# A change to a kernel

A Trainium2 kernel in raw Bass. Each change is traced through the code before it is run; then its result is given, and at the end why.

## The inputs

From the reference program:

~~~python
kernel_name = 'mk_decoder_postln_d1_seqx_r8_e9cbe8'
~~~

The reference program's inputs, by name, type and shape:

~~~text
x: float32 [8, 128, 128]
ctx_1024: float32 [8, 128, 128]
L0_attn_qkv_w: float32 [384, 128]
L0_attn_qkv_b: float32 [384]
L0_attn_proj_w: float32 [128, 128]
L0_attn_proj_b: float32 [128]
L0_attn_rel_emb: float32 [16, 199, 8]
L0_xattn_wq: float32 [128, 128]
L0_xattn_wk: float32 [128, 128]
L0_xattn_wv: float32 [128, 128]
L0_xattn_wo: float32 [128, 128]
L0_ffn_router_w: float32 [64, 128]
L0_ffn_correction_bias: float32 [64]
L0_ffn_up_w: float32 [64, 128, 64]
L0_ffn_down_w: float32 [64, 64, 128]
L0_ffn_shared_up_w: float32 [128, 256]
L0_ffn_shared_down_w: float32 [256, 128]
~~~

## The kernel

This version passes the check below. Parts that the changes do not touch are left out, as marked.

~~~python
from contextlib import ExitStack
import concourse.bass as bass
from concourse import mybir
F32 = mybir.dt.float32
BF16 = mybir.dt.bfloat16
F16 = mybir.dt.float16
F32R = mybir.dt.float32r
ALU = mybir.AluOpType
ACT = mybir.ActivationFunctionType
AX = mybir.AxisListType
NB, L, D = 8, 128, 128
H, HD = 16, 8
NG, GH = 4, 4
MAX_REL = 100
NREL = 2 * MAX_REL - 1
REL0 = L - MAX_REL
NEG = 1.0e8
CAUSAL = -1.0e30
SCALE = float(HD) ** -0.5
EPS = 1e-5
E, TOPK, EG, TOPG = 64, 8, 8, 4
ES = E // EG
IM = 64
NPAIR = E // 2
NSH = 2
ROUTE_SCALE = 2.5
LO = 4096.0
HB = 4
HT = HB * L
NV = HD + 1
NU = NB * NG
STAGES = 2 * NU
LT = 1
LV = LT + 1
M = LV + NG + 1
MOE0 = STAGES + LV
CH = NPAIR + NSH
LD = 4
STEPS = MOE0 + 2 * CH + LD
R = LD + 1
PARTS = 8
BACK, TURN, PROJ, TOKENS, USE = 0, 2, 4, 8, 10
NORM = 7
BATCHES = [(range(0, 2), 1), (range(2, 4), 2), (range(4, 8), 0.5)]
ROUTE0 = [NG * (NB + seqs[-1]) + M + USE + 2 for seqs, _ in BATCHES]
CT = [ROUTE0[1] + 5, ROUTE0[2] + 17]
BS, BX, BP, BO, BM, BN = (0, 1), 2, (3, 4), 5, 6, 7
PREP_BANKS = [0, 1, 2, 3, 4, 6, 7]
TASKS = (["w_self", "x0", "q0", "x1", "q1", "rel", "k0", "k1", "v0", "v1", "w_cross", "ctx0", "ctx1"]
         + [f"bias{n}" for n in range(L // 4)]
         + ["kc0", "kc1", "vc0", "vc1", "w_router"])
def by_vector(task):
    if task.startswith("bias"):
        i = 4 * int(task[4:])
        return i < REL0 or i >= MAX_REL
    return task in ("w_self", "rel", "k0", "k1", "v0", "v1")
def out_count(task, vector):
    return sum(by_vector(t) == vector for t in TASKS[:TASKS.index(task) + 1])
def piece(n):
    size = 2 * E * IM // NB
    return n // (NB // 2), slice(n % (NB // 2) * size, (n % (NB // 2) + 1) * size)
def high_by_vector(k):
    return k % 2 == 0
def rest_by_pool(k):
    return k < CH and k % 3 > 0
def count(which, k, value=True):
    return sum(which(n) == value for n in range(k + 1))
def probs_by_vector(U):
    return U < NU and U % 2 == 0
def probs_copied(U):
    v = probs_by_vector(U)
    return v, sum(probs_by_vector(n) == v for n in range(U + 1))
def decoder_layer(nc, x, ctx_in, qkv_w, qkv_b, proj_w, proj_b, rel_emb, wq, wk, wv, wo,
                  router_w, corr, up_w, down_w, sh_up, sh_down, out):
    with ExitStack() as ctx:
        def sb(name, shape, dt=F32):
            return ctx.enter_context(nc.sbuf_tensor(name, shape, dt))
        def sem(name):
            return ctx.enter_context(nc.semaphore(name))
        ps = [ctx.enter_context(nc.psum_tensor(f"bank{n}", [128, 512], F32)) for n in range(8)]
        with ExitStack() as first:
            def sb1(name, shape, dt=F32):
                return first.enter_context(nc.sbuf_tensor(name, shape, dt))
            pos = sb1("pos", [128, H * NB, L])
            k_t = sb1("k_t", [128, NB * L])
            ctx_t = sb1("ctx_t", [128, NB * L])
            w_raw = sb1("w_raw", [128, 4, D])
            wc_raw = sb1("wc_raw", [128, 4, D])
            spread = sb1("spread", [128, 2 * 32 * 128])
        q_spread = spread[:, :].rearrange("p (r i n) -> p r i n", r=2, i=32)
        experts = spread[:, :].rearrange("p (w n) -> p w n", w=2)
        w_hi = sb("w_hi", [128, 2, E * IM], F32R)
        w_lo = sb("w_lo", [128, 2, E * IM], F32R)
        x2_hi = sb("x2_hi", [128, NB * L], F32R)
        x2_lo = sb("x2_lo", [128, NB * L], F32R)
        sh_hi = sb("sh_hi", [128, 2, NSH * 128], F32R)
        sh_lo = sb("sh_lo", [128, 2, NSH * 128], F32R)
        relu_sb = sb("relu_sb", [128, HT])
        sq = sb("sq", [128, 2, HT])
        unit = sb("unit", [128, 3, HT])
        unit_hi = sb("unit_hi", [128, R, HT], F32R)
        unit_lo = sb("unit_lo", [128, R, HT], F32R)
        ident = sb("ident", [128, 128])
        identb = sb("identb", [128, 128], BF16)
        ident_h = sb("ident_h", [128, 128], F16)
        head_mask = sb("head_mask", [128, H])
        slot_mask = sb("slot_mask", [128, GH])
        group_mask = sb("group_mask", [128, NG])
        rel_mask = sb("rel_mask", [128, L])
        causal = sb("causal", [128, L], BF16)
# ... lines 111 to 122 left out
        rw_t = sb("rw_t", [128, E])
        rel_t = sb("rel_t", [128, 2 * L])
        x_t = sb("x_t", [128, NB * L])
        q_t = sb("q_t", [128, NB * L])
        kc_t = sb("kc_t", [128, NB * L])
        v_aug = sb("v_aug", [128, 2, NB, H, NV])
        k_bd = sb("k_bd", [128, 2, GH, L])
        q_bd = sb("q_bd", [128, 2, NG, L])
        qc_t = q_t
        probs = sb("probs", [128, 3, 512])
        probs_t = sb("probs_t", [128, 3, 512])
        neg_max = sb("neg_max", [128, 4, GH])
        o_t = sb("o_t", [128, 2, 512])
        rden = sb("rden", [128, 2, H])
# ... lines 137 to 171 left out
        y_stats = sb("y_stats", [128, HB, 6])
        y_mom = sb("y_mom", [128, HB, 2])
        y_ln = sb("y_ln", [128, HB])
        y_rstd = sb("y_rstd", [128, HB])
        y_out = ctx_tok
        loads = ["x", "w", "w2", "rel", "rel2", "qkvb", "vb", "pb", "ctx", "c0", "c1", "c2", "c3", "rw", "corr",
                 "sup", "sdn", "up", "down"]
        ld = {n: sem(f"ld_{n}") for n in loads}
        ident_made = sem("ident_made")
        masks_made = sem("masks_made")
        consts_made = sem("consts_made")
        pads_made = sem("pads_made")
        xb_made = sem("xb_made")
        pool_chain = sem("pool_chain")
        w_high = sem("w_high")
        lo_ready_p = sem("lo_ready_p")
        qk_ready = sem("qk_ready")
        task_done = sem("task_done")
# ... lines 190 to 198 left out
        ct_ready = sem("ct_ready")
        h_ready = sem("h_ready")
        c_ready = sem("c_ready")
        down_done = sem("down_done")
        y_ready = sem("y_ready")
        yback_ready = sem("yback_ready")
        bank_zero = sem("bank_zero")
        out_v = sem("out_v")
        groups_made = sem("groups_made")
        spread_ready = sem("spread_ready")
        v_chain = sem("v_chain")
        max_ready = sem("max_ready")
        pt_out_v = sem("pt_out_v")
# ... lines 212 to 219 left out
        w_split = sem("w_split")
# ... lines 221 to 223 left out
        out_a = sem("out_a")
# ... lines 225 to 231 left out
        qc_out = sem("qc_out")
# ... lines 233 to 241 left out
        def bank_of(task):
            return ps[PREP_BANKS[TASKS.index(task) % len(PREP_BANKS)]]
        def wait_high(eng, k):
            v = high_by_vector(k)
            eng.wait_ge(hi_ready_v if v else hi_ready_a, count(high_by_vector, k, v))
        def wait_rest(eng, k):
            p = rest_by_pool(k)
            eng.wait_ge(lo_ready_p if p else lo_ready_v, count(rest_by_pool, k, p))
        @block.sync
        def _(sp):
            sp.dma_start(x_tok[:, :, :], x.rearrange("b i d -> i b d")).then_inc(ld["x"], 16)
            sp.dma_start(w_raw[:, 0:3, :], qkv_w.rearrange("(c r) d -> r c d", r=128)).then_inc(ld["w"], 16)
            sp.dma_start(w_raw[:, 3, :], proj_w).then_inc(ld["w2"], 16)
            sp.dma_start(qkvb_col[:, :], qkv_b.rearrange("(c r) -> r c", r=128),
                         allow_slow_non_contiguous=True).then_inc(ld["qkvb"], 16)
            rel_v = rel_emb.rearrange("h m d -> m h d")
            sp.dma_start(rel_raw[:, 0, :].rearrange("m (h d) -> m h d", h=H), rel_v[0:128]).then_inc(ld["rel"], 16)
            sp.dma_start(rel_raw[0:NREL - 128, 1, :].rearrange("m (h d) -> m h d", h=H),
                         rel_v[128:NREL]).then_inc(ld["rel2"], 16)
            sp.dma_start(ctx_tok[:, :, :], ctx_in.rearrange("b i d -> i b d")).then_inc(ld["ctx"], 16)
            sp.dma_start(vb_row[:, :], qkv_b[2 * D:3 * D].partition_broadcast(128)).then_inc(ld["vb"], 16)
            for n, w in enumerate((wq, wk, wv, wo)):
                sp.dma_start(wc_raw[:, n, :], w).then_inc(ld[f"c{n}"], 16)
            sp.dma_start(pb_row[:, :], proj_b.partition_broadcast(128)).then_inc(ld["pb"], 16)
            sp.dma_start(rw_raw[:, :], router_w).then_inc(ld["rw"], 16)
            sp.dma_start(corr_row[:, :], corr.partition_broadcast(128)).then_inc(ld["corr"], 16)
            sp.dma_start(shared[:, 0, :], sh_up).then_inc(ld["sup"], 16)
            sp.dma_start(shared[:, 1, :].rearrange("p (c d) -> p c d", c=NSH), sh_down.rearrange("(c i) d -> i c d", c=NSH)).then_inc(ld["sdn"], 16)
            sp.wait_ge(task_done, TASKS.index(f"bias{L // 4 - 1}") + 1)
            sp.dma_start(experts[:, 0, :].rearrange("p (e i) -> p e i", e=E), up_w.rearrange("e d i -> d e i")).then_inc(ld["up"], 16)
            sp.dma_start(experts[:, 1, :].rearrange("p (c d) -> p c d", c=NPAIR), down_w.rearrange("(c e) i d -> (e i) c d", e=2)).then_inc(ld["down"], 16)
            for f in range(2):
                sp.wait_ge(y_done, f + 1)
                sp.dma_start(out[f * HB:(f + 1) * HB].rearrange("b i d -> i b d"),
                             y_out[:, f * HB:(f + 1) * HB, :]).then_inc(stored, 16)
            sp.wait_ge(stored, 32)
        @block.gpsimd
        def _(pool):
            chain = [0]
            def link(ins):
                chain[0] += 1
                ins.then_inc(pool_chain, 1)
                pool.wait_ge(pool_chain, chain[0])
            link(nc.gpsimd.memset(ident[:, :], 0.0))
            link(nc.gpsimd.affine_select(out=ident[:, :], in_=ident[:, :], compare_op=ALU.not_equal, fill=1.0,
                                         base=0, pattern=[[-1, 128]], channel_multiplier=1))
            nc.gpsimd.tensor_copy(identb[:, :], ident[:, :]).then_inc(ident_made, 1)
            nc.gpsimd.tensor_copy(ident_h[:, :], ident[:, :]).then_inc(pads_made, 1)
            link(nc.gpsimd.memset(head_mask[:, :], 1.0))
            link(nc.gpsimd.affine_select(out=head_mask[:, :], in_=head_mask[:, :], compare_op=ALU.is_ge, fill=0.0,
# ... lines 292 to 294 left out
            nc.gpsimd.memset(rel_t[:, :], 0.0).then_inc(pads_made, 1)
            nc.gpsimd.memset(v_aug[:, :, :, :, HD:NV], 1.0).then_inc(pads_made, 1)
            link(nc.gpsimd.memset(rel_mask[:, :], 0.0))
            link(nc.gpsimd.affine_select(out=rel_mask[:, :], in_=rel_mask[:, :], compare_op=ALU.is_ge, fill=-NEG,
# ... lines 299 to 302 left out
            nc.gpsimd.affine_select(out=causal[:, :], in_=causal[:, :], compare_op=ALU.is_ge, fill=CAUSAL,
                                    base=0, pattern=[[-1, L]], channel_multiplier=1).then_inc(consts_made, 1)
            nc.gpsimd.memset(eps_col[:, :], EPS).then_inc(consts_made, 1)
            nc.gpsimd.memset(gscore[:, :, 8:16], -3.0e38).then_inc(consts_made, 1)
            nc.gpsimd.memset(glist[:, :, TOPG:8], -3.0e38).then_inc(consts_made, 1)
            pool.wait_ge(ld["x"], 16)
            pool.wait_ge(ld["pb"], 16)
            pool.wait_ge(task_done, TASKS.index("x1") + 1)
            nc.gpsimd.tensor_tensor(x_tok[:, :, :], x_tok[:, :, :],
                                    pb_row[:, :].unsqueeze(1).broadcast_to([128, NB, D]), ALU.add).then_inc(xb_made, 1)
            for B in range(2 * NB):
                b, r = B % NB, B % 2
                if B >= 2:
                    pool.wait_ge(scores_ready, 4 * (B - 1))
                if B == 0:
                    pool.wait_ge(groups_made, 2)
                    pool.wait_ge(out_v, out_count("k1", True))
                    pool.wait_ge(out_a, out_count("q1", False))
                if B == NB:
                    pool.wait_ge(out_a, out_count("kc1", False))
                keys = (k_t if B < NB else kc_t)[:, b * L:(b + 1) * L]
                nc.gpsimd.tensor_tensor(k_bd[:, r], keys.unsqueeze(1).broadcast_to([128, GH, L]),
                                        slot_mask[:, :].unsqueeze(2).broadcast_to([128, GH, L]),
                                        ALU.mult).then_inc(qk_ready, 1)
                if B >= NB:
                    pool.wait_ge(qc_out, b + 1)
                queries = (q_t if B < NB else qc_t)[:, b * L:(b + 1) * L]
                nc.gpsimd.tensor_tensor(q_bd[:, r], queries.unsqueeze(1).broadcast_to([128, NG, L]),
                                        group_mask[:, :].unsqueeze(2).broadcast_to([128, NG, L]),
                                        ALU.mult).then_inc(qk_ready, 1)
                if B >= NB:
                    if b == 0:
                        pool.wait_ge(scores_ready, NU)
                        pool.wait_ge(ld["sup"], 16)
                        pool.wait_ge(ld["sdn"], 16)
                        pool.wait_ge(ld["up"], 16)
                        nc.gpsimd.tensor_copy(sh_hi[:, :, :], shared[:, :, :])
                    if b == NB // 2:
                        pool.wait_ge(ld["down"], 16)
                    way, cols = piece(b)
                    nc.gpsimd.tensor_copy(w_hi[:, way, cols], experts[:, way, cols]).then_inc(w_high, 1)
                if B == 1:
                    link(nc.gpsimd.memset(select[:, :, :, :], 0.0))
                    link(nc.gpsimd.affine_select(out=select[:, :, :, :], in_=select[:, :, :, :],
                                                 compare_op=ALU.not_equal, fill=1.0, base=0,
                                                 pattern=[[-2, NPAIR], [-1, 2], [0, IM]], channel_multiplier=1))
                    nc.gpsimd.affine_select(out=select[:, :, :, :], in_=select[:, :, :, :],
# ... lines 350 to 352 left out
            for k in range(2 * CH):
                if rest_by_pool(k):
                    wait_high(pool, k)
                    if k >= R:
                        pool.wait_ge(down_done, k - R + 1)
                    nc.gpsimd.tensor_tensor(unit_lo[:, k % R], unit[:, k % 3], unit_hi[:, k % R],
                                            ALU.subtract).then_inc(lo_ready_p, 1)
        @block.tensor
        def _(pe):
            def start(task):
                n = TASKS.index(task)
                if n >= len(PREP_BANKS):
                    before = TASKS[n - len(PREP_BANKS)]
                    v = by_vector(before)
                    pe.wait_ge(out_v if v else out_a, out_count(before, v))
            def transposes(task, blocks, rows=128):
                start(task)
                for n, src in enumerate(blocks):
                    cols = src.shape[0]
                    last = nc.tensor.transpose(bank_of(task)[:, n * 128:n * 128 + cols], src, ident[0:cols, 0:cols])
                last.then_inc(task_done, 1)
            def project(task, w, src, half):
                start(task)
                nc.tensor.matmul(bank_of(task)[:, :], w, src[:, half * HT:(half + 1) * HT],
                                 start=True, stop=True).then_inc(task_done, 1)
            def values(task, w, src, half):
                start(task)
                for n in range(HB):
                    b = half * HB + n
                    last = nc.tensor.matmul(bank_of(task)[:, n * D:(n + 1) * D], src[:, b * L:(b + 1) * L], w,
                                            start=True, stop=True)
                last.then_inc(task_done, 1)
# ... lines 385 to 410 left out
            for n in range(L // 4):
# ... lines 412 to 414 left out
                for m in range(4):
                    i = 4 * n + m
                    last = nc.tensor.matmul(bank_of(f"bias{n}")[:, m * 128:(m + 1) * 128],
                                            rel_t[:, L - 1 - i:2 * L - 1 - i], q_spread[:, i // 32 % 2, i % 32, :],
                                            start=True, stop=True)
                last.then_inc(task_done, 1)
            pe.wait_ge(out_a, out_count("ctx1", False))
            project("kc0", wc_t[:, 1, :], ctx_t, 0)
            project("kc1", wc_t[:, 1, :], ctx_t, 1)
# ... lines 424 to 426 left out
            transposes("w_router", [rw_raw[:, :]])
            pe.wait_ge(out_v, sum(by_vector(t) for t in TASKS))
            pe.wait_ge(out_a, sum(not by_vector(t) for t in TASKS))
            pe.wait_ge(bank_zero, 1)
            pe.wait_ge(consts_made, 1)
            pe.wait_ge(pads_made, 3)
            def scores(U):
                B, g = U // NG, U % NG
                b, r, bank = B % NB, B % 2, ps[BS[U % 2]]
                if U >= 2:
                    pe.wait_ge(exp_done, U - 1)
                if g == 0:
                    pe.wait_ge(qk_ready, 2 * (B + 1))
                keys = k_bd[:, r].rearrange("p h j -> p (h j)")
                if U < NU:
                    for h4 in range(GH):
                        row = (g * GH + h4) * NB + b
                        nc.tensor.matmul(bank[:, h4 * L:(h4 + 1) * L], pos[:, row, :], ident[:, :],
                                         start=(h4 == 0), stop=False, is_transpose=True, skip_group_check=True)
                    last = nc.tensor.matmul(bank[:, :], q_bd[:, r, g, :], keys, start=False, stop=True,
                                            skip_group_check=True)
                else:
                    nc.tensor.matmul(bank[:, :].rearrange("p (h j) -> p h j", h=GH), identb[:, :],
                                     causal[:, :].unsqueeze(1).broadcast_to([128, GH, L]), start=True, stop=False)
                    last = nc.tensor.matmul(bank[:, :], q_bd[:, r, g, :], keys, start=False, stop=True)
                last.then_inc(scores_ready, 1)
            def wait_probs(U):
                v, n = probs_copied(U)
                pe.wait_ge(pt_out_v if v else pt_out_a, n)
            def transpose_probs(U):
                pe.wait_ge(exp_done, U + 1)
                if U >= 2:
                    wait_probs(U - 2)
                for h4 in range(GH):
                    last = nc.tensor.transpose(ps[BP[U % 2]][:, h4 * L:(h4 + 1) * L],
                                               probs[:, U % 3, h4 * L:(h4 + 1) * L], ident[:, :])
                last.then_inc(probst_ready, 1)
            def values_of(U):
                B, g = U // NG, U % NG
                wait_probs(U)
                if g == 0 and B >= 1:
                    pe.wait_ge(ot_out, B)
                for h4 in range(GH):
                    last = nc.tensor.matmul(ps[BO][32 * h4:32 * h4 + NV, g * L:(g + 1) * L],
                                            v_aug[:, B // NB, B % NB, g * GH + h4, :],
                                            probs_t[:, U % 3, h4 * L:(h4 + 1) * L], start=True, stop=True)
                last.then_inc(pv_done, 1)
            def back(B):
                pe.wait_ge(ot_out, B + 1)
                if B >= 1:
                    pe.wait_ge(on_ready, B)
                for g in range(NG):
                    last = nc.tensor.transpose(ps[BM][:, g * 128:(g + 1) * 128], o_t[:, B % 2, g * 128:(g + 1) * 128],
                                               ident[:, :])
                last.then_inc(back_ready, 1)
            def turn_outputs(B):
                pe.wait_ge(on_ready, B + 1)
                if B >= 2:
                    pe.wait_ge(xt_out, B - 1)
                if NG * B + M + TURN > CT[0]:
                    pe.wait_ge(ct_out, 1)
                nc.tensor.transpose(ps[BN][:, 0:128], o_norm[:, B % 2, :], ident[:, :]).then_inc(ont_ready, 1)
            def read_tokens(B):
                pe.wait_ge(qc_out, B + 1) if B < NB else pe.wait_ge(logit_exp, B - NB + 1)
            def output_projection(B):
                pe.wait_ge(ont_out, B + 1)
                if B >= 1:
                    pe.wait_ge(mom_ready, B)
                if B >= 2:
                    read_tokens(B - 2)
                w = w_t[:, 3, :] if B < NB else wc_t[:, 3, :]
                nc.tensor.matmul(ps[BX][:, 0:D], on_t[:, B % 2, :], w, start=True, stop=True)\
                    .then_inc(proj_ready, 1)
            def turn_tokens(B):
                pe.wait_ge(x_norm, B + 1)
                src = (x1_tok if B < NB else x2_tok)[:, B % NB, :]
                pe.wait_ge(ont_out, min(B + 2, 2 * NB))
                if NG * B + M + TOKENS > CT[0]:
                    pe.wait_ge(ct_out, 1)
                nc.tensor.transpose(ps[BN][:, 0:D], src, ident[:, :]).then_inc(xt_ready, 1)
            def use_tokens(B):
                b = B % NB
                pe.wait_ge(xt_out, B + 1)
                pe.wait_ge(mom_ready, min(B + 2, 2 * NB))
                if B == 2 * NB - 1:
                    read_tokens(B - 1)
                if B < NB:
                    nc.tensor.matmul(ps[BX][:, 0:L], wc_t[:, 0, :], x1_t[:, b % 2, :], start=True, stop=True)\
                        .then_inc(q_ready, 1)
                else:
                    nc.tensor.matmul(ps[BX][:, 0:E], x2_t[:, b * L:(b + 1) * L], rw_t[:, :],
                                     start=True, stop=True).then_inc(logit_ready, 1)
            def turn_weights(f):
                pe.wait_ge(comb_ready, f + 2)
                pe.wait_ge(ont_out, min((CT[f] - M - TURN) // NG + 1, 2 * NB))
                pe.wait_ge(xt_out, min((CT[f] - M - TOKENS) // NG + 1, 2 * NB))
                for n in range(HB):
                    last = nc.tensor.transpose(ps[BN][:, n * 64:(n + 1) * 64].bitcast(F16),
                                               comb_split[:, n, :, :].rearrange("p s e -> p (s e)"), ident_h[:, :])
                last.then_inc(ct_ready, 1)
            def product(bank, w, act, first, last):
                for n, (a, b) in enumerate(((0, 0), (1, 0), (0, 1))):
                    ins = nc.tensor.matmul(bank, w[a], act[b], start=(first and n == 0), stop=(last and n == 2))
                return ins
            def expert_up(k):
                f, c = k // CH, k % CH - NSH
                if k >= 2:
                    pe.wait_ge(relu_ready, k - 1)
                if c == -NSH:
                    pe.wait_ge(x2_split, (f + 1) * HB)
                if k == 0:
                    pe.wait_ge(w_split, NB)
                    pe.wait_ge(exp_done, STAGES)
                if c >= 0:
                    w = [t[:, 0, c * 128:(c + 1) * 128] for t in (w_hi, w_lo)]
                else:
                    w = [t[:, 0, (c + NSH) * 128:(c + NSH + 1) * 128] for t in (sh_hi, sh_lo)]
                product(ps[BS[k % 2]][:, :], w, [t[:, f * HT:(f + 1) * HT] for t in (x2_hi, x2_lo)],
                        True, True).then_inc(h_ready, 1)
            def spread_weights(k):
                f, c = k // CH, k % CH - NSH
# ... lines 548 to 572 left out
            def turn_y(f):
                pe.wait_ge(y_out_t, f + 1)
                if f == 0:
                    pe.wait_ge(on_ready, 2 * NB)
                else:
                    pe.wait_ge(ymom_ready, 1)
                for n in range(HB):
                    last = nc.tensor.transpose(ps[BM][:, n * D:(n + 1) * D], y_t[:, n * L:(n + 1) * L], ident[:, :])
                last.then_inc(yback_ready, 1)
# ... lines 582 to 604 left out
        def _(act):
            chain = [0]
            def link(ins):
                chain[0] += 1
                ins.then_inc(a_chain, 1)
                act.wait_ge(a_chain, chain[0])
            act.preload_act_table_set("natural_log_exp_and_others")
            def done(task):
                act.wait_ge(task_done, TASKS.index(task) + 1)
                return bank_of(task)[:, :]
# ... lines 615 to 633 left out
            def exps(U):
                act.wait_ge(max_ready, U + 1)
                if U >= 3:
                    act.wait_ge(probst_ready, U - 2)
                for h4 in range(GH):
                    last = nc.scalar.activation(probs[:, U % 3, h4 * L:(h4 + 1) * L],
                                                ps[BS[U % 2]][:, h4 * L:(h4 + 1) * L], ACT.Exp,
                                                bias=neg_max[:, U % 4, h4:h4 + 1])
                last.then_inc(exp_done, 1)
            def probs_out(U):
                act.wait_ge(probst_ready, U + 1)
                if U >= 3:
                    act.wait_ge(pv_done, U - 2)
                nc.scalar.copy(probs_t[:, U % 3, :], ps[BP[U % 2]][:, :]).then_inc(pt_out_a, 1)
            def outputs_out(B):
                act.wait_ge(pv_done, NG * (B + 1))
                if B >= 2:
                    act.wait_ge(back_ready, B - 1)
                nc.scalar.copy(o_t[:, B % 2, :], ps[BO][:, :]).then_inc(ot_out, 1)
            def turned_out(B):
                act.wait_ge(ont_ready, B + 1)
                if B >= 2:
                    act.wait_ge(proj_ready, B - 1)
                nc.scalar.copy(on_t[:, B % 2, :], ps[BN][:, 0:128]).then_inc(ont_out, 1)
            def deviation(B):
                act.wait_ge(mom_ready, B + 1)
                link(nc.scalar.activation(ln_var[:, B % 2], moments[:, B % 2, 1:2], ACT.Ln, bias=eps_col[:, :]))
                nc.scalar.activation(rstd[:, B % 2], ln_var[:, B % 2], ACT.Exp, scale=-0.5).then_inc(rstd_ready, 1)
            def tokens_out(B):
                act.wait_ge(xt_ready, B + 1)
                b = B % NB
                if 2 <= B < NB:
                    act.wait_ge(q_ready, B - 1)
                if B == NB:
                    act.wait_ge(task_done, len(TASKS))
                dst = x1_t[:, b % 2, :] if B < NB else x2_t[:, b * L:(b + 1) * L]
                if B >= NB:
                    nc.scalar.copy(x2_hi[:, b * L:(b + 1) * L], ps[BN][:, 0:D])
                nc.scalar.copy(dst, ps[BN][:, 0:D]).then_inc(xt_out, 1)
            def queries_out(B):
                b = B % NB
                if B < NB:
                    act.wait_ge(q_ready, b + 1)
                    act.wait_ge(qk_ready, 2 * (b + 1))
                    nc.scalar.copy(qc_t[:, b * L:(b + 1) * L], ps[BX][:, 0:L]).then_inc(qc_out, 1)
                else:
                    act.wait_ge(logit_ready, b + 1)
                    if b in (HB, HB + 2):
                        act.wait_ge(exp_read, (b - HB) // 2 + 1)
                    nc.scalar.activation(r_exp[:, b % HB, :], ps[BX][:, 0:E], ACT.Exp, scale=-1.0)\
                        .then_inc(logit_exp, 1)
            def weights_out(f):
                act.wait_ge(ct_ready, f + 1)
                nc.scalar.copy(comb_t[:, f * HT:(f + 1) * HT], ps[BN][:, 0:HT // 2].bitcast(F16)).then_inc(ct_out, 1)
            def squares(k):
                act.wait_ge(h_ready, k + 1)
                if k == 0:
                    act.wait_ge(w_split, NB)
                else:
                    act.wait_ge(sq_ready, k)
                nc.scalar.activation(relu_sb[:, :], ps[BS[k % 2]][:, :], ACT.Relu).then_inc(relu_ready, 1)
                if k >= 2:
                    act.wait_ge(unit_ready, k - 1)
                act.wait_ge(relu_ready, k + 1)
                nc.scalar.activation(sq[:, k % 2], relu_sb[:, :], ACT.Square).then_inc(sq_ready, 1)
            def unit_high(k):
                act.wait_ge(unit_ready, k + 1)
                if k >= R:
                    act.wait_ge(down_done, k - R + 1)
                nc.scalar.copy(unit_hi[:, k % R], unit[:, k % 3]).then_inc(hi_ready_a, 1)
            def y_copy(f):
                act.wait_ge(down_done, (f + 1) * CH)
                if f == 1:
                    act.wait_ge(yback_ready, 1)
                nc.scalar.copy(y_t[:, :], ps[(BO, BN)[f]][:, :]).then_inc(y_out_t, 1)
            def y_deviation(f):
                act.wait_ge(ymom_ready, f + 1)
                link(nc.scalar.activation(y_ln[:, :], y_mom[:, :, 1], ACT.Ln, bias=eps_col[:, :]))
                nc.scalar.activation(y_rstd[:, :], y_ln[:, :], ACT.Exp, scale=-0.5).then_inc(yrstd_ready, 1)
# ... lines 713 to 737 left out
        def _(dve):
            chain = [0]
            def link(ins):
                chain[0] += 1
                ins.then_inc(v_chain, 1)
                dve.wait_ge(v_chain, chain[0])
            def done(task):
                dve.wait_ge(task_done, TASKS.index(task) + 1)
                return bank_of(task)[:, :]
# ... lines 747 to 750 left out
            nc.vector.tensor_reduce(group_mask[:, :], head_mask[:, :].rearrange("p (g h) -> p g h", g=NG),
                                    AX.X, ALU.add).then_inc(groups_made, 1)
            nc.vector.tensor_copy(w_t[:, :, :].rearrange("p c d -> p (c d)"), done("w_self")).then_inc(out_v, 1)
            dve.wait_ge(pads_made, 2)
            nc.vector.tensor_copy(rel_t[:, REL0:REL0 + NREL], done("rel")[:, 0:NREL]).then_inc(out_v, 1)
            def spread_queries(c):
                if c >= 2:
                    dve.wait_ge(task_done, TASKS.index(f"bias{8 * (c - 1) - 1}") + 1)
                src = q_t[:, 32 * NB * c:32 * NB * (c + 1)].rearrange("p (i b) -> p i b", b=NB)
                for h in range(H):
                    last = nc.vector.tensor_scalar(q_spread[:, c % 2, :, h * NB:(h + 1) * NB], src,
                                                   head_mask[:, h:h + 1], None, ALU.mult)
                last.then_inc(spread_ready, 1)
            def keys_out(half):
                nc.vector.tensor_scalar(k_t[:, half * HT:(half + 1) * HT], done(f"k{half}"), qkvb_col[:, 1:2], SCALE,
                                        ALU.add, ALU.mult).then_inc(out_v, 1)
            def values_out(half):
                nc.vector.tensor_tensor(v_aug[:, 0, half * HB:(half + 1) * HB, :, 0:HD],
                                        done(f"v{half}").rearrange("p (b h d) -> p b h d", b=HB, h=H),
                                        vb_row[:, :].rearrange("p (h d) -> p h d", h=H).unsqueeze(1)
                                        .broadcast_to([128, HB, H, HD]), ALU.add).then_inc(out_v, 1)
            def bias_out(n):
                nc.vector.tensor_tensor(pos[:, :, 4 * n:4 * n + 4], done(f"bias{n}").rearrange("p (i r) -> p r i", i=4),
                                        rel_mask[:, 4 * n:4 * n + 4].unsqueeze(1).broadcast_to([128, H * NB, 4]),
                                        ALU.add).then_inc(out_v, 1)
            dve.wait_ge(out_a, out_count("q0", False))
            spread_queries(0)
            dve.wait_ge(ld["qkvb"], 16)
# ... lines 779 to 784 left out
            dve.wait_ge(masks_made, 2)
            for n in range(L // 4):
                if n == 7:
                    dve.wait_ge(out_a, out_count("q1", False))
                if n in (7, 16):
                    spread_queries(2 + (n > 8))
                if by_vector(f"bias{n}"):
                    bias_out(n)
            def maxima(U):
                dve.wait_ge(scores_ready, U + 1)
                if U >= 4:
                    dve.wait_ge(exp_done, U - 3)
                nc.vector.tensor_reduce(neg_max[:, U % 4, :], ps[BS[U % 2]][:, :].rearrange("p (h j) -> p h j", h=GH),
                                        AX.X, ALU.max, negate=True).then_inc(max_ready, 1)
            def probs_out(U):
                dve.wait_ge(probst_ready, U + 1)
                if U >= 3:
                    dve.wait_ge(pv_done, U - 2)
                nc.vector.tensor_copy(probs_t[:, U % 3, :], ps[BP[U % 2]][:, :]).then_inc(pt_out_v, 1)
            def normalise(B):
                dve.wait_ge(back_ready, B + 1)
                if B >= 2:
                    dve.wait_ge(ont_ready, B - 1)
                o = ps[BM][:, :].rearrange("p (h c) -> p h c", h=H)
                link(nc.vector.reciprocal(rden[:, B % 2, :], o[:, :, HD]))
                nc.vector.tensor_tensor(o_norm[:, B % 2, :].rearrange("p (h d) -> p h d", h=H), o[:, :, 0:HD],
                                        rden[:, B % 2, :].unsqueeze(2).broadcast_to([128, H, HD]), ALU.mult)\
                    .then_inc(on_ready, 1)
            def residual(B):
                dve.wait_ge(proj_ready, B + 1)
                if B == 0:
                    dve.wait_ge(xb_made, 1)
                base = (x_tok if B < NB else x1_tok)[:, B % NB, :]
                link(nc.vector.tensor_tensor(res[:, B % 2, :], ps[BX][:, 0:D], base, ALU.add))
                link(nc.vector.bn_stats(stats[:, B % 2, :], res[:, B % 2, :]))
                nc.vector.bn_aggr(moments[:, B % 2, :], stats[:, B % 2, :]).then_inc(mom_ready, 1)
            def layer_norm(B):
                dve.wait_ge(rstd_ready, B + 1)
                dst = (x1_tok if B < NB else x2_tok)[:, B % NB, :]
                nc.vector.tensor_scalar(dst, res[:, B % 2, :], moments[:, B % 2, 0:1], rstd[:, B % 2, :],
                                        ALU.subtract, ALU.mult).then_inc(x_norm, 1)
# ... lines 826 to 885 left out
                        .then_inc(comb_ready, 1)
            def split_weights(n):
                dve.wait_ge(w_high, n + 1)
                if n == 0:
                    nc.vector.tensor_tensor(sh_lo[:, :, :], shared[:, :, :], sh_hi[:, :, :], ALU.subtract)
                way, cols = piece(n)
                nc.vector.tensor_tensor(w_lo[:, way, cols], experts[:, way, cols], w_hi[:, way, cols],
                                        ALU.subtract).then_inc(w_split, 1)
            def split_tokens(b):
                cols = slice(b * L, (b + 1) * L)
                dve.wait_ge(xt_out, NB + b + 1)
                nc.vector.tensor_tensor(x2_lo[:, cols], x2_t[:, cols], x2_hi[:, cols], ALU.subtract)\
                    .then_inc(x2_split, 1)
            def units(k):
                f, c = k // CH, k % CH - NSH
                dve.wait_ge(sq_ready, k + 1)
                if k >= 3:
                    wait_rest(dve, k - 3)
                if c >= 0:
                    n = f * NPAIR + c
                    dve.wait_ge(c_ready, n + 1)
                    ins = nc.vector.tensor_tensor(unit[:, k % 3], ps[BP[n % 2]][:, :], sq[:, k % 2], ALU.mult)
                else:
                    ins = nc.vector.tensor_copy(unit[:, k % 3], sq[:, k % 2])
                ins.then_inc(unit_ready, 1)
            def units_high(k):
                dve.wait_ge(unit_ready, k + 1)
                if k >= R:
                    dve.wait_ge(down_done, k - R + 1)
                nc.vector.tensor_copy(unit_hi[:, k % R], unit[:, k % 3]).then_inc(hi_ready_v, 1)
            def units_rest(k):
                wait_high(dve, k)
                if k >= R:
                    dve.wait_ge(down_done, k - R + 1)
                nc.vector.tensor_tensor(unit_lo[:, k % R], unit[:, k % 3], unit_hi[:, k % R],
                                        ALU.subtract).then_inc(lo_ready_v, 1)
            def y_residual(f):
                dve.wait_ge(yback_ready, f + 1)
                if f:
                    dve.wait_ge(yrstd_ready, 1)
                link(nc.vector.tensor_tensor(y_res[:, :, :].rearrange("p n d -> p (n d)"), ps[BM][:, :],
                                             x2_tok[:, f * HB:(f + 1) * HB, :].rearrange("p n d -> p (n d)"), ALU.add))
                for n in range(HB):
                    last = nc.vector.bn_stats(y_stats[:, n, :], y_res[:, n, :])
                link(last)
                for n in range(HB):
                    last = nc.vector.bn_aggr(y_mom[:, n, :], y_stats[:, n, :])
                last.then_inc(ymom_ready, 1)
            def y_norm(f):
                dve.wait_ge(yrstd_ready, f + 1)
                for n in range(HB):
                    last = nc.vector.tensor_scalar(y_out[:, f * HB + n, :], y_res[:, n, :], y_mom[:, n, 0:1],
                                                   y_rstd[:, n:n + 1], ALU.subtract, ALU.mult)
                last.then_inc(y_done, 1)
            for s in range(STEPS):
# ... lines 941 to 948 left out
                if 0 <= k < 2 * CH:
                    units(k)
                for q, (_, rate) in enumerate(BATCHES):
                    for part in range(PARTS):
                        if s - ROUTE0[q] == int(part / rate):
                            route(q, part)
                if (s - NG * NB - 2) % NG == 0 and 0 <= (s - NG * NB - 2) // NG < NB:
                    split_weights((s - NG * NB - 2) // NG)
                if (s - M - TOKENS - 2) % NG == 0 and NB <= (s - M - TOKENS - 2) // NG < 2 * NB:
                    split_tokens((s - M - TOKENS - 2) // NG - NB)
                if k == CH + LD + 3:
                    y_residual(0)
                if k == CH + LD + 5:
# ... lines 962 to 968 left out
_INS = ["x", "ctx_1024", "L0_attn_qkv_w", "L0_attn_qkv_b", "L0_attn_proj_w", "L0_attn_proj_b", "L0_attn_rel_emb",
        "L0_xattn_wq", "L0_xattn_wk", "L0_xattn_wv", "L0_xattn_wo", "L0_ffn_router_w", "L0_ffn_correction_bias",
        "L0_ffn_up_w", "L0_ffn_down_w", "L0_ffn_shared_up_w", "L0_ffn_shared_down_w"]
def kernel(**inputs):
# ... lines 973 to 978 left out
    for name in _INS:
        a = _np.ascontiguousarray(inputs[name])
        arrays[f"in_{name}"] = a
        args.append(nc.dram_tensor(f"in_{name}", a.shape, _mybir.dt.from_np(a.dtype), kind="ExternalInput").ap())
    args.append(nc.dram_tensor("out_0", (NB, L, D), F32, kind="ExternalOutput").ap())
# ... lines 984 to 987 left out
~~~

## The check

Each version is built for the chip and then run in the instruction-level simulator with its race detector on. The run must end, and the outputs must be finite and agree with the reference within bounds. A version can fail by a data race, a semaphore race, a deadlock, NaN or inf, wrong values, a read of memory that it has not written, or a refusal by the build. The simulator fills memory that was never written with NaN and refuses most reads of bytes that still belong to an earlier tile.

## Change 1, to the kernel above

~~~diff
--- before.py
+++ after.py
@@ -88,13 +88,19 @@
             wc_raw = sb1("wc_raw", [128, 4, D])
             spread = sb1("spread", [128, 2 * 32 * 128])
         q_spread = spread[:, :].rearrange("p (r i n) -> p r i n", r=2, i=32)
-        experts = spread[:, :].rearrange("p (w n) -> p w n", w=2)
         w_hi = sb("w_hi", [128, 2, E * IM], F32R)
         w_lo = sb("w_lo", [128, 2, E * IM], F32R)
         x2_hi = sb("x2_hi", [128, NB * L], F32R)
         x2_lo = sb("x2_lo", [128, NB * L], F32R)
         sh_hi = sb("sh_hi", [128, 2, NSH * 128], F32R)
         sh_lo = sb("sh_lo", [128, 2, NSH * 128], F32R)
+        with ExitStack() as second:
+            def sb2(name, shape, dt=F32):
+                return second.enter_context(nc.sbuf_tensor(name, shape, dt))
+            k_bd = sb2("k_bd", [128, 2, 2, GH, L], F32R)
+            q_bd = sb2("q_bd", [128, 2, 2, NG, L], F32R)
+            kc_hi = sb2("kc_hi", [128, NB * L])
+            incoming = sb2("incoming", [128, 2, 2 * E * IM // NB])
         relu_sb = sb("relu_sb", [128, HT])
         sq = sb("sq", [128, 2, HT])
         unit = sb("unit", [128, 3, HT])
@@ -126,8 +132,8 @@
         q_t = sb("q_t", [128, NB * L])
         kc_t = sb("kc_t", [128, NB * L])
         v_aug = sb("v_aug", [128, 2, NB, H, NV])
-        k_bd = sb("k_bd", [128, 2, GH, L])
-        q_bd = sb("q_bd", [128, 2, NG, L])
+        k_hi = sb("k_hi", [128, NB * L])
+        q_hi = sb("q_hi", [128, NB * L])
         qc_t = q_t
         probs = sb("probs", [128, 3, 512])
         probs_t = sb("probs_t", [128, 3, 512])
@@ -175,7 +181,7 @@
         y_rstd = sb("y_rstd", [128, HB])
         y_out = ctx_tok
         loads = ["x", "w", "w2", "rel", "rel2", "qkvb", "vb", "pb", "ctx", "c0", "c1", "c2", "c3", "rw", "corr",
-                 "sup", "sdn", "up", "down"]
+                 "sup", "sdn", "experts"]
         ld = {n: sem(f"ld_{n}") for n in loads}
         ident_made = sem("ident_made")
         masks_made = sem("masks_made")
@@ -202,6 +208,8 @@
         down_done = sem("down_done")
         y_ready = sem("y_ready")
         yback_ready = sem("yback_ready")
+        heads_split = sem("heads_split")
+        qc_split = sem("qc_split")
         bank_zero = sem("bank_zero")
         out_v = sem("out_v")
         groups_made = sem("groups_made")
@@ -267,9 +275,20 @@
             sp.dma_start(corr_row[:, :], corr.partition_broadcast(128)).then_inc(ld["corr"], 16)
             sp.dma_start(shared[:, 0, :], sh_up).then_inc(ld["sup"], 16)
             sp.dma_start(shared[:, 1, :].rearrange("p (c d) -> p c d", c=NSH), sh_down.rearrange("(c i) d -> i c d", c=NSH)).then_inc(ld["sdn"], 16)
-            sp.wait_ge(task_done, TASKS.index(f"bias{L // 4 - 1}") + 1)
-            sp.dma_start(experts[:, 0, :].rearrange("p (e i) -> p e i", e=E), up_w.rearrange("e d i -> d e i")).then_inc(ld["up"], 16)
-            sp.dma_start(experts[:, 1, :].rearrange("p (c d) -> p c d", c=NPAIR), down_w.rearrange("(c e) i d -> (e i) c d", e=2)).then_inc(ld["down"], 16)
+            for n in range(NB):
+                if n == 0:
+                    sp.wait_ge(task_done, TASKS.index(f"bias{L // 4 - 1}") + 1)
+                if n >= 2:
+                    sp.wait_ge(w_split, n - 1)
+                way, cols = piece(n)
+                if way == 0:
+                    sp.dma_start(incoming[:, n % 2, :].rearrange("p (e i) -> p e i", i=IM),
+                                 up_w[cols.start // IM:cols.stop // IM].rearrange("e d i -> d e i"))\
+                        .then_inc(ld["experts"], 16)
+                else:
+                    sp.dma_start(incoming[:, n % 2, :].rearrange("p (c d) -> p c d", d=D),
+                                 down_w.rearrange("(c e) i d -> (e i) c d", e=2)[:, cols.start // D:cols.stop // D])\
+                        .then_inc(ld["experts"], 16)
             for f in range(2):
                 sp.wait_ge(y_done, f + 1)
                 sp.dma_start(out[f * HB:(f + 1) * HB].rearrange("b i d -> i b d"),
@@ -312,35 +331,33 @@
                                     pb_row[:, :].unsqueeze(1).broadcast_to([128, NB, D]), ALU.add).then_inc(xb_made, 1)
             for B in range(2 * NB):
                 b, r = B % NB, B % 2
+                cols = slice(b * L, (b + 1) * L)
                 if B >= 2:
                     pool.wait_ge(scores_ready, 4 * (B - 1))
                 if B == 0:
                     pool.wait_ge(groups_made, 2)
-                    pool.wait_ge(out_v, out_count("k1", True))
-                    pool.wait_ge(out_a, out_count("q1", False))
-                if B == NB:
-                    pool.wait_ge(out_a, out_count("kc1", False))
-                keys = (k_t if B < NB else kc_t)[:, b * L:(b + 1) * L]
-                nc.gpsimd.tensor_tensor(k_bd[:, r], keys.unsqueeze(1).broadcast_to([128, GH, L]),
-                                        slot_mask[:, :].unsqueeze(2).broadcast_to([128, GH, L]),
-                                        ALU.mult).then_inc(qk_ready, 1)
+                    pool.wait_ge(task_done, TASKS.index(f"bias{L * 3 // 16 - 1}") + 1)
+                if B in (0, NB):
+                    pool.wait_ge(heads_split, 2 if B == 0 else 3)
+                for part, keys in enumerate((k_hi if B < NB else kc_hi, k_t if B < NB else kc_t)):
+                    nc.gpsimd.tensor_tensor(k_bd[:, part, r], keys[:, cols].unsqueeze(1).broadcast_to([128, GH, L]),
+                                            slot_mask[:, :].unsqueeze(2).broadcast_to([128, GH, L]),
+                                            ALU.mult).then_inc(qk_ready, 1)
                 if B >= NB:
-                    pool.wait_ge(qc_out, b + 1)
-                queries = (q_t if B < NB else qc_t)[:, b * L:(b + 1) * L]
-                nc.gpsimd.tensor_tensor(q_bd[:, r], queries.unsqueeze(1).broadcast_to([128, NG, L]),
-                                        group_mask[:, :].unsqueeze(2).broadcast_to([128, NG, L]),
-                                        ALU.mult).then_inc(qk_ready, 1)
+                    pool.wait_ge(qc_split, b + 1)
+                for part, queries in enumerate((q_hi, q_t)):
+                    nc.gpsimd.tensor_tensor(q_bd[:, part, r], queries[:, cols].unsqueeze(1).broadcast_to([128, NG, L]),
+                                            group_mask[:, :].unsqueeze(2).broadcast_to([128, NG, L]),
+                                            ALU.mult).then_inc(qk_ready, 1)
                 if B >= NB:
                     if b == 0:
                         pool.wait_ge(scores_ready, NU)
                         pool.wait_ge(ld["sup"], 16)
                         pool.wait_ge(ld["sdn"], 16)
-                        pool.wait_ge(ld["up"], 16)
                         nc.gpsimd.tensor_copy(sh_hi[:, :, :], shared[:, :, :])
-                    if b == NB // 2:
-                        pool.wait_ge(ld["down"], 16)
+                    pool.wait_ge(ld["experts"], 16 * (b + 1))
                     way, cols = piece(b)
-                    nc.gpsimd.tensor_copy(w_hi[:, way, cols], experts[:, way, cols]).then_inc(w_high, 1)
+                    nc.gpsimd.tensor_copy(w_hi[:, way, cols], incoming[:, b % 2]).then_inc(w_high, 1)
                 if B == 1:
                     link(nc.gpsimd.memset(select[:, :, :, :], 0.0))
                     link(nc.gpsimd.affine_select(out=select[:, :, :, :], in_=select[:, :, :, :],
@@ -430,25 +447,29 @@
             pe.wait_ge(bank_zero, 1)
             pe.wait_ge(consts_made, 1)
             pe.wait_ge(pads_made, 3)
+            def product(bank, w, act, first, last):
+                for n, (a, b) in enumerate(((0, 0), (1, 0), (0, 1))):
+                    ins = nc.tensor.matmul(bank, w[a], act[b], start=(first and n == 0), stop=(last and n == 2),
+                                           skip_group_check=True)
+                return ins
             def scores(U):
                 B, g = U // NG, U % NG
                 b, r, bank = B % NB, B % 2, ps[BS[U % 2]]
                 if U >= 2:
                     pe.wait_ge(exp_done, U - 1)
                 if g == 0:
-                    pe.wait_ge(qk_ready, 2 * (B + 1))
-                keys = k_bd[:, r].rearrange("p h j -> p (h j)")
+                    pe.wait_ge(qk_ready, 4 * (B + 1))
                 if U < NU:
                     for h4 in range(GH):
                         row = (g * GH + h4) * NB + b
                         nc.tensor.matmul(bank[:, h4 * L:(h4 + 1) * L], pos[:, row, :], ident[:, :],
                                          start=(h4 == 0), stop=False, is_transpose=True, skip_group_check=True)
-                    last = nc.tensor.matmul(bank[:, :], q_bd[:, r, g, :], keys, start=False, stop=True,
-                                            skip_group_check=True)
                 else:
                     nc.tensor.matmul(bank[:, :].rearrange("p (h j) -> p h j", h=GH), identb[:, :],
-                                     causal[:, :].unsqueeze(1).broadcast_to([128, GH, L]), start=True, stop=False)
-                    last = nc.tensor.matmul(bank[:, :], q_bd[:, r, g, :], keys, start=False, stop=True)
+                                     causal[:, :].unsqueeze(1).broadcast_to([128, GH, L]), start=True, stop=False,
+                                     skip_group_check=True)
+                last = product(bank[:, :], [q_bd[:, n, r, g, :] for n in range(2)],
+                               [k_bd[:, n, r].rearrange("p h j -> p (h j)") for n in range(2)], False, True)
                 last.then_inc(scores_ready, 1)
             def wait_probs(U):
                 v, n = probs_copied(U)
@@ -524,10 +545,6 @@
                     last = nc.tensor.transpose(ps[BN][:, n * 64:(n + 1) * 64].bitcast(F16),
                                                comb_split[:, n, :, :].rearrange("p s e -> p (s e)"), ident_h[:, :])
                 last.then_inc(ct_ready, 1)
-            def product(bank, w, act, first, last):
-                for n, (a, b) in enumerate(((0, 0), (1, 0), (0, 1))):
-                    ins = nc.tensor.matmul(bank, w[a], act[b], start=(first and n == 0), stop=(last and n == 2))
-                return ins
             def expert_up(k):
                 f, c = k // CH, k % CH - NSH
                 if k >= 2:
@@ -674,7 +691,8 @@
                 b = B % NB
                 if B < NB:
                     act.wait_ge(q_ready, b + 1)
-                    act.wait_ge(qk_ready, 2 * (b + 1))
+                    act.wait_ge(qk_ready, 4 * (b + 1))
+                    nc.scalar.activation(q_hi[:, b * L:(b + 1) * L].bitcast(F32R), ps[BX][:, 0:L], ACT.Identity)
                     nc.scalar.copy(qc_t[:, b * L:(b + 1) * L], ps[BX][:, 0:L]).then_inc(qc_out, 1)
                 else:
                     act.wait_ge(logit_ready, b + 1)
@@ -761,6 +779,9 @@
                     last = nc.vector.tensor_scalar(q_spread[:, c % 2, :, h * NB:(h + 1) * NB], src,
                                                    head_mask[:, h:h + 1], None, ALU.mult)
                 last.then_inc(spread_ready, 1)
+            def split_heads(hi, t, cols):
+                link(nc.vector.tensor_copy(hi[:, cols].bitcast(F32R), t[:, cols]))
+                return nc.vector.tensor_tensor(t[:, cols], t[:, cols], hi[:, cols], ALU.subtract)
             def keys_out(half):
                 nc.vector.tensor_scalar(k_t[:, half * HT:(half + 1) * HT], done(f"k{half}"), qkvb_col[:, 1:2], SCALE,
                                         ALU.add, ALU.mult).then_inc(out_v, 1)
@@ -788,6 +809,12 @@
                     dve.wait_ge(out_a, out_count("q1", False))
                 if n in (7, 16):
                     spread_queries(2 + (n > 8))
+                if n == 10:
+                    dve.wait_ge(out_v, out_count("k1", True))
+                    split_heads(k_hi, k_t, slice(0, NB * L)).then_inc(heads_split, 1)
+                if n == 17:
+                    dve.wait_ge(spread_ready, 4)
+                    split_heads(q_hi, q_t, slice(0, NB * L)).then_inc(heads_split, 1)
                 if by_vector(f"bias{n}"):
                     bias_out(n)
             def maxima(U):
@@ -889,7 +916,7 @@
                 if n == 0:
                     nc.vector.tensor_tensor(sh_lo[:, :, :], shared[:, :, :], sh_hi[:, :, :], ALU.subtract)
                 way, cols = piece(n)
-                nc.vector.tensor_tensor(w_lo[:, way, cols], experts[:, way, cols], w_hi[:, way, cols],
+                nc.vector.tensor_tensor(w_lo[:, way, cols], incoming[:, n % 2], w_hi[:, way, cols],
                                         ALU.subtract).then_inc(w_split, 1)
             def split_tokens(b):
                 cols = slice(b * L, (b + 1) * L)
@@ -952,6 +979,13 @@
                     for part in range(PARTS):
                         if s - ROUTE0[q] == int(part / rate):
                             route(q, part)
+                if s == 2:
+                    split_heads(kc_hi, kc_t, slice(0, NB * L)).then_inc(heads_split, 1)
+                if (s - M - USE - 2) % NG == 0 and 0 <= (s - M - USE - 2) // NG < NB:
+                    b = (s - M - USE - 2) // NG
+                    dve.wait_ge(qc_out, b + 1)
+                    nc.vector.tensor_tensor(q_t[:, b * L:(b + 1) * L], q_t[:, b * L:(b + 1) * L],
+                                            q_hi[:, b * L:(b + 1) * L], ALU.subtract).then_inc(qc_split, 1)
                 if (s - NG * NB - 2) % NG == 0 and 0 <= (s - NG * NB - 2) // NG < NB:
                     split_weights((s - NG * NB - 2) // NG)
                 if (s - M - TOKENS - 2) % NG == 0 and NB <= (s - M - TOKENS - 2) // NG < 2 * NB:
~~~

### Trace

1. The diff, in order.
 - `experts` goes. A stack `second` adds `k_bd`, `q_bd`, `kc_hi` and `incoming` ahead of `relu_sb`.
 - Later, `k_bd`/`q_bd` are replaced by `k_hi`/`q_hi`.
 - Semaphores `up` and `down` become the single `experts`. `heads_split` and `qc_split` are added.
 - SP loads eight pieces into two `incoming` slots.
 - Pool builds high and rest parts of keys and queries (four `qk_ready` per B) and takes `w_hi` from `incoming`.
 - PE's `product` moves up and serves the scores in `BS` banks.
 - ACT writes `q_hi` and waits on `4 * (b + 1)`.
 - DVE adds `split_heads` at n=10, n=17 and s=2, a subtraction per b, and reads `incoming` in `split_weights`.

2. Space and overlays, with offsets from the start of `first`.
 - `pos` 0-64K, `k_t` 64-68K, `ctx_t` 68-72K, `w_raw` 72-74K, `wc_raw` 74-76K, `spread` 76-108K.
 - After the close: `w_hi` 0-32K, `w_lo` 32-64K, `x2_hi` 64-68K, `x2_lo` 68-72K, `sh_hi` 72-74K, `sh_lo` 74-76K.
 - `second`: `k_bd` is 2·2·4·128·4 = 8K at 76-84K, `q_bd` 84-92K, `kc_hi` 92-96K, `incoming` 2·1024·4 = 8K at 96-104K. It stays inside `spread`.
 - Then `relu_sb` 76-78K, `sq` 78-82K, `unit` 82-88K, `unit_hi` 88-98K, `unit_lo` 98-108K, as before.
 - Outside, 4K+4K leaves and 4K+4K comes. The size does not grow.

3. Does Pool write `k_bd`/`q_bd` while `q_spread` half 0 (76-92K) is still read? Half 0 serves bias0-7 and bias16-23. Pool waits for `TASKS.index(f"bias{L * 3 // 16 - 1}") + 1`, and 128·3//16-1 = 23. Bias24-31 use half 1, at 92-108K. The wait on bias23 settles this one.

4. Half 1 holds `kc_hi` and `incoming`. SP's first piece waits on bias31. `kc_hi` is written at s=2 after the DVE maxima. Their calls are in lines left out, but `maxima` waits on `scores_ready`, and PE issues scores only after all `out_a` and `out_v` counts. With a maximum taken by then, both `kc_t` and the end of bias31 are covered.

5. Do the late tenants meet the early ones? `relu_sb` is written after `h_ready` 1 and `w_split` 8. `expert_up(0)` waits on `exp_done` 64, so every score product has finished reading `k_bd`/`q_bd`. `w_split` 8 means that both slots of `incoming` have been read. Nothing overlaps in time.

6. Splits in place. k: at n=10 DVE waits on `out_v` for k1, rounds into `k_hi`, links, and subtracts. q: at n=17 it waits on `spread_ready` 4, so the last spread has read the unsplit `q_t`. Pool at B=0 waits on `heads_split` 2, and at B=8 on 3. All increments come from DVE in program order. Writers of `k_hi`, `q_hi` and `kc_hi` precede their readers.

7. Cross queries. ACT for b=0 waits on `qk_ready` 4: Pool's two q products for B=0 are counted, so `q_hi` and `q_t` of that block are free. For b=7 it waits on 32. The `q_hi` write has no increment, but the following `qc_t` copy on ACT has one, and the Trainium skill (ScalarE/VectorE queues in the PSUM page) calls that queue strict FIFO. DVE's subtraction at s = 19+4b waits on `qc_out` b+1; Pool at B=8+b waits on `qc_split` b+1. The values add up: high plus rest, the low·low product alone dropped.

8. PE operands. `k_bd` and `q_bd` are F32R, written by Pool as F32R; the hi parts multiply rounded values by masks of 0 or 1. The sequence is the transposes or the causal matmul with a start, then `product(..., False, True)`, three accumulating matmuls. `product` is defined before all its users. The bank and the start flags keep the former arrangement.

9. Progress of the loads. SP n=2 waits on `w_split` 1. DVE's `split_weights(0)` is at s=34 and needs `w_high` 1. Pool gives that at B=8 after `scores_ready` 32. Pool at B=10 needs piece 2, hence `w_split` 1, before the products of B=11, whose scores start at U=44, well past s=34. The last trip, n=7, waits on `w_split` 6, given at s=54, with Pool at B=15 feeding U=60. No cycle appears. Slot n%2 is rewritten only once `w_split` n-1 shows piece n-2 consumed by DVE, which itself waited on Pool's copy.

10. The increments on `ld["experts"]`. For n=0 SP waits on bias31 and issues; for n=1 `if n >= 2` is false, so it issues with no wait. Two DMAs are therefore in flight, each `.then_inc(ld["experts"], 16)`. Pool at b=0 does `pool.wait_ge(ld["experts"], 16 * (b + 1))`, that is 16. Which DMA can bring it to 16? Value 16 is reached by piece 0 alone, by piece 1 alone, or by a mix of the two. The DMA page of the Trainium skill says that completion is not FIFO per issuing engine, and that two DMAs in flight on one semaphore let a wait for 16·(k+1) pass before DMA k has landed.

11. Does another wait cover piece 0? Pool at B=8 also has `scores_ready` 32, `sup` and `sdn`, none of which follow the piece. DVE's read of `incoming` follows `w_high`, which rests on the same wait. The pattern repeats: n=2 is issued after `w_split` 1, while piece 1 may be outstanding, and Pool's wait for 32 can then be met with part of piece 2. At b=7 the wait is for 128, the total, and is exact. The former code had one semaphore for `up` and one for `down`; `stored` is shared, but SP waits only on its total of 32.

12. Weighing. Overlays, splits, products and progress all close. What stays open is the wait for 16 on `ld["experts"]`, which two unordered DMA increments can meet; this holds on every schedule, whatever the simulated timing. The unordered read of `incoming[:, 0]` is its consequence, so a data race ranks second. The forecast is a semaphore race at Pool's wait for the first piece.

Verdict before the run: it fails with a semaphore race (chance of passing: 8 in 100).

### Result

The version failed with a semaphore race.

~~~text
SemaphoreRace: Pool (I-189) waits for semaphore $117 ld_experts >= 16, which can be met by SP (I-70) (incremented it to 16) and also by SP (I-71) (incremented it to 32): on hardware the wait may pass after either.
~~~

## Trying a fix

Step 10 found it: Pool I-189 is the wait for 16 at b=0, and SP I-70 and I-71 are pieces 0 and 1, both in flight on `ld_experts`. A repair must give each `incoming` slot its own semaphore and count pieces per slot.

~~~diff
--- before.py
+++ after.py
@@ -182,5 +182,5 @@
         y_out = ctx_tok
         loads = ["x", "w", "w2", "rel", "rel2", "qkvb", "vb", "pb", "ctx", "c0", "c1", "c2", "c3", "rw", "corr",
-                 "sup", "sdn", "experts"]
+                 "sup", "sdn", "experts0", "experts1"]
         ld = {n: sem(f"ld_{n}") for n in loads}
         ident_made = sem("ident_made")
@@ -285,9 +285,9 @@
                     sp.dma_start(incoming[:, n % 2, :].rearrange("p (e i) -> p e i", i=IM),
                                  up_w[cols.start // IM:cols.stop // IM].rearrange("e d i -> d e i"))\
-                        .then_inc(ld["experts"], 16)
+                        .then_inc(ld[f"experts{n % 2}"], 16)
                 else:
                     sp.dma_start(incoming[:, n % 2, :].rearrange("p (c d) -> p c d", d=D),
                                  down_w.rearrange("(c e) i d -> (e i) c d", e=2)[:, cols.start // D:cols.stop // D])\
-                        .then_inc(ld["experts"], 16)
+                        .then_inc(ld[f"experts{n % 2}"], 16)
             for f in range(2):
                 sp.wait_ge(y_done, f + 1)
@@ -356,5 +356,5 @@
                         pool.wait_ge(ld["sdn"], 16)
                         nc.gpsimd.tensor_copy(sh_hi[:, :, :], shared[:, :, :])
-                    pool.wait_ge(ld["experts"], 16 * (b + 1))
+                    pool.wait_ge(ld[f"experts{b % 2}"], 16 * (b // 2 + 1))
                     way, cols = piece(b)
                     nc.gpsimd.tensor_copy(w_hi[:, way, cols], incoming[:, b % 2]).then_inc(w_high, 1)
~~~

Each slot carries four pieces, so Pool waits for 16, 32, 48 and 64 on each semaphore. Piece n+2 is issued only after `w_split` n+1, which follows Pool's wait for piece n through `w_high`; no later increment can meet an earlier wait. One semaphore more and no SBUF bytes are taken. The remaining risk is a fault in the head splits or left-out lines that the first message hid; steps 3 to 9 make it small. Chance of passing: 87 in 100.

The patched version passed the check.

The pass confirms that the per-slot counts close the race and that no further fault shows in the check; the patched version was not run on a chip. The patch cures the fault and gives up no overlap and no part of the change. "A repair must give each `incoming` slot its own semaphore" is too strong: SP could instead wait for each piece to land before issuing the next, giving up the overlap of two loads.

## Why change 1 failed

The rule is from the Trainium skill's DMA page: an increment not ordered after an earlier DMA's completion can fill a count on their shared semaphore. Before the change, `up` and `down` each had a semaphore with one DMA. A chip could be harmed: the page reports stale reads on trn2 from this pattern. Pool could copy unlanded bytes of `incoming[:, 0]` into `w_hi`, and DVE could subtract from them.

The trace in hindsight. The forecast was right. Steps 10 and 11 decided it and hold, the second also for the wait for 32 and the exact total at b=7. Step 4 leans on the left-out lines that call `maxima`, and marks that; the patched version keeps those lines, so its pass settles that doubt for the check, along with the overlays, splits, products and load progress of steps 2 to 9. The second fault named, the unordered read of `incoming[:, 0]`, is a consequence of the same wait and is absent from the patched version.

To carry over. Where several DMAs increment one semaphore, count how many can be in flight at each wait. If a second is issued before the first is known to have landed, a wait for the first one's count does not identify it, even when both come from one queue.
